# A change to a kernel

A Trainium2 kernel in Tile for eight cores. Each change is traced through the code before it is run; then its result is given, and at the end why.

## The inputs

From the reference program:

~~~python
kernel_name = 'mk_flamingo_gated_d1_seqx_r4_fb8cf6'
~~~

The reference program's inputs, by name, type and shape, before any split over the cores:

~~~text
x: bfloat16 [16, 256, 512]
ctx_2048: bfloat16 [16, 256, 512]
g_xattn: bfloat16 [1]
g_ffn: bfloat16 [1]
L0_xattn_ssm_kernel: bfloat16 [32, 512]
L0_xattn_D: bfloat16 [32]
L0_ffn_conv_w: bfloat16 [512, 2]
L0_ffn_Wq: bfloat16 [512, 256]
L0_ffn_Wk: bfloat16 [512, 256]
L0_ffn_Wv: bfloat16 [512, 512]
L0_ffn_Wg: bfloat16 [512, 512]
L0_ffn_router_w: bfloat16 [16, 32, 2]
L0_ffn_Wout: bfloat16 [512, 512]
~~~

## The kernel

This version passes the check below.

~~~python
import numpy as np
import concourse.bass as bass
import concourse.tile as tile
from concourse import mybir
F32 = mybir.dt.float32
I32 = mybir.dt.int32
BF16 = mybir.dt.bfloat16
F16 = mybir.dt.float16
ACT = mybir.ActivationFunctionType
ALU = mybir.AluOpType
AX = mybir.AxisListType
P = 128
L = 512
NH = 4
NB = 16
EPS = 1e-5
ORDER = (1, 2, 3, 0)
def input_shard_spec():
    core = ("core_a", "core_b", "hbm")
    return {
        "x": (None, core, None),
        "ctx_2048": (None, core, None),
        "L0_xattn_ssm_kernel": (core, None),
        "L0_xattn_D": (core,),
    }
def _consts():
    p = np.arange(P)
    b = p % NB
    j = p // NB
    eye = np.eye(P, dtype=np.float32)
    same = j[:, None] == j[None, :]
    mask = (same & (b[:, None] <= b[None, :])).astype(np.float32)
    tri = (p[::-1, None] <= p[None, :]).astype(np.float32)
    blk = p[:, None] // 32 == p[None, :] // 32
    cen = eye - blk.astype(np.float32) / 32.0
    sel = (p[:, None] // 32 == np.arange(4)[None, :]).astype(np.float32)
    inv = 1.0 / 10000.0 ** (np.arange(0, 16, 2, dtype=np.float32) / 16.0)
    ang = b[:, None].astype(np.float32) * inv[None, :]
    cos, sin = np.cos(ang), np.sin(ang)
    cc = np.concatenate([cos, cos], 1)
    ss = np.concatenate([-sin, sin], 1)
    lp1 = (b[:, None] + 1).astype(np.float32)
    return np.concatenate([eye, eye, tri, mask, cen, cc, ss, sel, -sel, lp1, eye[::-1]], 1).astype(np.float16)
C_TRI, C_MASK, C_CEN, C_CC, C_SS, C_SEL, C_LP, C_FLIP = 256, 384, 512, 640, 656, 672, 680, 681
def kernel(tc, ins, outs):
    nc = tc.nc
    x, ctx = ins["x"], ins["ctx_2048"]
    out = outs[0]
    cst = _consts()
    NC_ = cst.shape[1]
    ctab = nc.inline_tensor(cst)
    kpad = nc.dram_tensor("kpad", [1, 2 * P], BF16)
    with tc.tile_pool(name="const", bufs=1) as cp, \
            tc.tile_pool(name="work", bufs=2) as wp, \
            tc.tile_pool(name="small", bufs=3) as sp, \
            tc.tile_pool(name="psx", bufs=1, space=bass.MemoryType.PSUM) as px:
        def bank(tag, bufs, dt=F32, n=512):
            return px.tile([P, n], dt, tag=tag, bufs=bufs, name=tag)
        ctx_sb = cp.tile([P, NH, L], BF16, name="ctx_sb")
        x_sb = cp.tile([P, NH, L], BF16, name="x_sb")
        zer = cp.tile([1, P], BF16, name="zer")
        cb = cp.tile([P, NC_], F16, name="cb")
        toep = cp.tile([P, NH, L], F16, name="toep")
        toepr = cp.tile([P, NH, L], BF16, name="toepr")
        dvec = cp.tile([P, NH], BF16, name="dvec")
        gv = cp.tile([P, 2], BF16, name="gv")
        wqk = cp.tile([P, 4, 512], BF16, name="wqk")
        wv = cp.tile([P, 4, 512], BF16, name="wv")
        wg = cp.tile([P, 4, 512], BF16, name="wg")
        wo = cp.tile([P, 4, 512], BF16, name="wo")
        cw = cp.tile([P, 4, 2], BF16, name="cw")
        rwc = cp.tile([P, 4, 2], BF16, name="rwc")
        ka = ins["L0_xattn_ssm_kernel"][:, :]
        kp = kpad[:, :]
        def row_view(t, h, n=1):
            return t[:, 8 * h:8 * h + 8, :].rearrange("b j l -> j b l")
        def load_w(eng, dst, name):
            eng.dma_start(out=dst, in_=ins[name][:, :].rearrange("(t p) n -> p t n", p=P))
        def load_toep(eng, h):
            if h:
                src = bass.AP(ka.tensor, ka.offset + h * L - (P - 1), [[1, P], [1, L]])
                eng.dma_start(out=toepr[:, h, :], in_=src)
            else:
                eng.dma_start(out=toepr[:, h, P:], in_=bass.AP(ka.tensor, ka.offset + 1, [[1, P], [1, L - P]]))
                eng.dma_start(out=toepr[:, h, 0:P], in_=bass.AP(kp.tensor, kp.offset + 1, [[1, P], [1, P]]))
        h0 = ORDER[0]
        nc.sync.dma_start(out=cb[:], in_=ctab[:, :])
        nc.scalar.dma_start(out=ctx_sb[:, h0, :], in_=row_view(ctx, h0))
        load_toep(nc.sync, h0)
        nc.scalar.dma_start(out=x_sb[:, h0, :], in_=row_view(x, h0))
        nc.gpsimd.dma_start(out=gv[:, 0:1], in_=ins["g_xattn"][:].partition_broadcast(P))
        nc.gpsimd.dma_start(out=dvec[:], in_=ins["L0_xattn_D"][:].partition_broadcast(P))
        nc.gpsimd.dma_start(out=gv[:, 1:2], in_=ins["g_ffn"][:].partition_broadcast(P))
        nc.gpsimd.memset(zer[:], 0.0)
        nc.gpsimd.dma_start(out=kp[:, 0:P], in_=zer[:])
        nc.gpsimd.dma_start(out=kp[:, P:2 * P], in_=ka[0:1, 0:P])
        load_w(nc.sync, wv[:], "L0_ffn_Wv")
        nc.sync.dma_start(out=rwc[:], in_=ins["L0_ffn_router_w"][:, :, :].rearrange("(t a) d r -> (a d) t r", a=4))
        nc.sync.dma_start(out=cw[:], in_=ins["L0_ffn_conv_w"][:, :].rearrange("(t p) k -> p t k", p=P))
        for h in ORDER[1:]:
            nc.sync.dma_start(out=x_sb[:, h, :], in_=row_view(x, h))
            nc.sync.dma_start(out=ctx_sb[:, h, :], in_=row_view(ctx, h))
            load_toep(nc.sync, h)
        load_w(nc.sync, wqk[:, :, 0:256], "L0_ffn_Wq")
        load_w(nc.sync, wqk[:, :, 256:512], "L0_ffn_Wk")
        load_w(nc.sync, wg[:], "L0_ffn_Wg")
        load_w(nc.sync, wo[:], "L0_ffn_Wout")
        identb = cp.tile([P, P], BF16, name="identb")
        nc.vector.tensor_copy(identb[:], cb[:, 0:P])
        ieye = cb[:, 0:256]
        ident = cb[:, 0:128]
        tri = cb[:, C_TRI:C_TRI + P]
        maskb = cb[:, C_MASK:C_MASK + P]
        ccb = cb[:, C_CC:C_CC + 16]
        ssb = cb[:, C_SS:C_SS + 16]
        lp1 = cp.tile([P, 1], F32, name="lp1")
        nc.gpsimd.tensor_copy(lp1[:], cb[:, C_LP:C_LP + 1])
        dvf = cp.tile([P, NH], F32, name="dvf")
        nc.gpsimd.tensor_copy(dvf[:], dvec[:])
        tg = cp.tile([P, 2], F32, name="tg")
        nc.scalar.activation(tg[:], gv[:], ACT.Tanh)
        xtp = [cp.tile([P, 4, 8, 17], F16, name="xtp%d" % c) for c in range(NH)]
        for c in range(NH):
            nc.gpsimd.memset(xtp[c][:, :, :, 0:1], 0.0)
        def rsqrt(v, n):
            i = sp.tile([P, n], I32, name="nwi%d" % n)
            nc.vector.tensor_scalar(i[:], v.bitcast(I32), 1, None, ALU.logical_shift_right)
            y = sp.tile([P, n], F32, name="nwy%d" % n)
            nc.vector.tensor_scalar(y[:].bitcast(I32), i[:], -1, 0x5F3759DF, ALU.mult, ALU.add)
            a = sp.tile([P, n], F32, name="nwa%d" % n)
            for _ in range(3):
                nc.vector.tensor_tensor(a[:], y[:], y[:], ALU.mult)
                nc.vector.scalar_tensor_tensor(a[:], a[:], -0.5, v, ALU.mult, ALU.mult)
                nc.vector.scalar_tensor_tensor(y[:], a[:], 1.5, y[:], ALU.add, ALU.mult)
            return y
        qn = cp.tile([P, 4, NH, L], F16, name="qn")
        def lnx(hs):
            n = len(hs)
            mv = sp.tile([P, n, 2], F32, name="mv%d" % n)
            for i, h in enumerate(hs):
                st = sp.tile([P, 6], F32, name="st")
                nc.vector.bn_stats(st[:], x_sb[:, h, :])
                nc.vector.bn_aggr(mv[:, i, :], st[:])
            ve = sp.tile([P, n], F32, name="ve%d" % n)
            nc.vector.tensor_scalar(ve[:], mv[:, :, 1], EPS, None, ALU.add)
            rs = rsqrt(ve[:], n)
            nc.vector.tensor_scalar(rs[:], rs[:], tg[:, 0:1], None, ALU.mult)
            for i, h in enumerate(hs):
                nc.vector.tensor_scalar(qn[:, 0, h, :], x_sb[:, h, :], mv[:, i, 0:1], rs[:, i:i + 1], ALU.subtract, ALU.mult)
        def rot_pe(h):
            for d in range(1, 4):
                rp = bank("m", 4)
                nc.tensor.matmul(rp[:], ieye[:, 16 * d:16 * d + P], qn[:, 0, h, :], start=True, stop=True)
                nc.scalar.copy(qn[:, d, h, :], rp[:])
        def rot_dma(h):
            for d in range(1, 4):
                k = 16 * d
                nc.sync.dma_start(out=qn[0:P - k, d, h, :], in_=qn[k:P, 0, h, :])
                nc.sync.dma_start(out=qn[P - k:P, d, h, :], in_=qn[0:k, 0, h, :])
        def toeplitz(h, eng):
            t0 = wp.tile([P, P], F16, name="t0")
            nc.vector.tensor_tensor(t0[:], toepr[:, h, 0:P], tri, ALU.mult)
            nc.vector.scalar_tensor_tensor(toep[:, h, 0:P], cb[:, C_FLIP:C_FLIP + P], dvf[:, h:h + 1], t0[:], ALU.mult, ALU.add)
            eng(toep[:, h, P:L], toepr[:, h, P:L])
        cwf = cp.tile([P, 4, 2], F32, name="cwf")
        dg = cp.tile([P, 2, 4, P], F16, name="dg")
        def prep_conv():
            nc.gpsimd.tensor_copy(cwf[:], cw[:])
            for k in range(2):
                for t in range(4):
                    nc.gpsimd.tensor_scalar(dg[:, k, t, :], ident, cwf[:, t, k:k + 1], None, ALU.mult)
        w2 = cp.tile([P, 2, 4, 16], F16, name="w2")
        wvc = cp.tile([P, 4, 512], F16, name="wvc")
        cenb = cp.tile([P, P], BF16, name="cenb")
        rsel = cp.tile([P, 4, 2, 4], BF16, name="rsel")
        wvT = cp.tile([P, 4, 512], BF16, name="wvT")
        def prep_v():
            nc.gpsimd.tensor_copy(cenb[:], cb[:, C_CEN:C_CEN + P])
            nc.gpsimd.tensor_tensor(rsel[:], rwc[:].unsqueeze(3).to_broadcast([P, 4, 2, 4]),
                                    cb[:, C_SEL:C_SEL + 8].rearrange("p (r a) -> p r a", r=2).unsqueeze(1).to_broadcast([P, 4, 2, 4]), ALU.mult)
            for u in range(4):
                tp = bank("m", 4, BF16, 512)
                for t in range(4):
                    nc.tensor.transpose(tp[:, P * t:P * t + P], wv[:, t, P * u:P * u + P], identb[:])
                nc.scalar.copy(wvT[:, u, :], tp[:])
            yield
            w2p = bank("t", 1)
            for t in range(4):
                wp_ = bank("m", 4)
                for u in range(4):
                    lhs = wvT[:, u, P * t:P * t + P]
                    nc.tensor.matmul(wp_[:, P * u:P * u + P], lhs, cenb[:], start=True, stop=True)
                    for r in range(2):
                        nc.tensor.matmul(w2p[:, 16 * t + 4 * u:16 * t + 4 * u + 4], lhs, rsel[:, u, r, :], start=(r == 0), stop=(r == 1))
                nc.scalar.copy(wvc[:, t, :], wp_[:])
            w2v = w2p[:, 0:64].rearrange("p (t a) -> p t a", t=4)
            nc.vector.tensor_copy(w2[:, 0], w2v)
            nc.vector.tensor_tensor(w2[:, 1], w2v, w2[:, 0], ALU.subtract)
            yield
        every = cp.tile([P, NH, 8, 512], BF16, name="every")
        xs = {}
        def xattn(h):
            cr = wp.tile([P, L], BF16, name="cr")
            ca = ctx_sb[:, h, :]
            back = bass.AP(ca.tensor, ca.offset + P - 1, [list(ca.ap[0]), [P, 4], [-1, P]])
            (nc.vector if h == h0 else nc.gpsimd).tensor_copy(cr[:].rearrange("p (k c) -> p k c", k=4), back)
            if h != h0:
                yield
            tp = bank("y", 2, BF16, 1024)
            tpv = tp[:, 0:768].rearrange("p (k c) -> p k c", k=4)
            for k in range(4):
                src = cr[:, P * k:P * k + P]
                nc.tensor.transpose(tpv[:, k, 0:128], src, identb[:])
                nc.tensor.transpose(tpv[:, k, 128:192], src, identb[:, 0:64])
            cT = wp.tile([P, 4, 192], F16, name="cT")
            nc.scalar.copy(cT[:], tpv)
            kv = wp.tile([P, 5, 4, P], F16, name="kv")
            for d in range(5):
                eng = nc.gpsimd if d >= 3 and h != h0 else nc.vector
                eng.tensor_tensor(kv[:, d, :, :], cT[:, :, 0:P], cT[:, :, 16 * d:16 * d + P], ALU.mult)
            yield
            acc = bank("acc", 1)
            nc.tensor.matmul(acc[:], identb[:], x_sb[:, h, :], start=True, stop=False)
            pend = []
            def reduce(last):
                for i, (d, z) in enumerate(pend):
                    nc.tensor.matmul(acc[:], ieye[:, P - 16 * d:2 * P - 16 * d] if d else ident, z[:],
                                     start=False, stop=(last and i == len(pend) - 1))
                pend.clear()
            for d in range(5):
                y = bank("y", 2)
                for k in range(4):
                    nc.tensor.matmul(y[:, P * k:L], kv[:, d, k, :], toep[:, h, 0:L - P * k], start=(k == 0), stop=(k == 3))
                ysb = wp.tile([P, L], F16, name="ysb", bufs=3)
                nc.scalar.copy(ysb[:], y[:])
                reduce(False)
                z = wp.tile([P, L], F16, name="z", bufs=4)
                nc.vector.tensor_tensor(z[:], ysb[:], qn[:, 0, h, :], ALU.mult)
                pend.append((d, z))
                if 1 <= d <= 3:
                    z2 = wp.tile([P, L], F16, name="z2", bufs=3)
                    nc.vector.tensor_tensor(z2[:], ysb[:], qn[:, d, h, :], ALU.mult)
                    pend.append((0, z2))
                yield
            reduce(True)
            x1 = wp.tile([P, L], F16, name="x1", bufs=4)
            nc.scalar.copy(x1[:], acc[:])
            s6 = sp.tile([P, 6], F32, name="s6")
            m2 = sp.tile([P, 2], F32, name="m2")
            nc.vector.bn_stats(s6[:], acc[:])
            nc.vector.bn_aggr(m2[:], s6[:])
            v1 = sp.tile([P, 1], F32, name="v1")
            nc.vector.tensor_scalar(v1[:], m2[:, 1:2], EPS, None, ALU.add)
            r1 = rsqrt(v1[:], 1)
            nb = sp.tile([P, 1], F32, name="nb")
            nc.vector.scalar_tensor_tensor(nb[:], m2[:, 0:1], -1.0, r1[:], ALU.mult, ALU.mult)
            xn = wp.tile([P, L], F16, name="xn", bufs=4)
            nc.scalar.activation(xn[:], acc[:], ACT.Identity, bias=nb[:], scale=r1[:])
            xs[h] = (x1, xn)
            yield
        def ffn(c, cc):
            x1, xn = xs[c]
            xt = bank("t", 1, F16, 1024)
            for t in range(4):
                nc.tensor.transpose(xt[:, P * t:P * t + P], xn[:, P * t:P * t + P], ident)
            xp = xtp[c]
            nc.scalar.copy(xp[:, :, :, 1:17], xt[:, 0:512].rearrange("p (t j b) -> p t j b", t=4, j=8))
            yield
            hps = bank("m", 4)
            for t in range(4):
                sl = slice(P * t, P * t + P)
                nc.tensor.matmul(hps[:, sl], dg[:, 1, t, :], xp[:, t, :, 1:17], start=True, stop=False)
                nc.tensor.matmul(hps[:, sl], dg[:, 0, t, :], xp[:, t, :, 0:16], start=False, stop=True)
            hT = wp.tile([P, 4, P], F16, name="hT")
            nc.scalar.activation(hT[:].rearrange("p t n -> p (t n)"), hps[:], ACT.Silu)
            yield
            dps = bank("m", 4)
            for t in range(4):
                for e in range(2):
                    nc.tensor.matmul(dps[:, 0:16], hT[:, t, :], w2[:, e, t, :], start=(t == 0 and e == 0), stop=(t == 3 and e == 1))
            qkps = bank("m", 4)
            for t in range(4):
                nc.tensor.matmul(qkps[:], hT[:, t, :], wqk[:, t, :], start=(t == 0), stop=(t == 3))
            sgn = sp.tile([P, 16], F16, name="sgn")
            nc.vector.tensor_scalar(sgn[:], dps[:, 0:16], 0.0, 2.0, ALU.is_ge, ALU.mult)
            nc.vector.tensor_scalar(sgn[:], sgn[:], -1.0, None, ALU.add)
            th = sp.tile([P, 16], F32, name="th")
            nc.scalar.activation(th[:], dps[:, 0:16], ACT.Tanh, scale=0.5)
            qk = wp.tile([P, 512], F16, name="qk")
            nc.scalar.activation(qk[:, 0:256], qkps[:, 0:256], ACT.Silu)
            nc.scalar.copy(qk[:, 256:512], qkps[:, 256:512])
            yield
            nc.tensor.matmul(dps[:, 32:48], maskb, sgn[:], start=True, stop=True)
            gps = bank("m", 4)
            for t in range(4):
                nc.tensor.matmul(gps[:], hT[:, t, :], wg[:, t, :], start=(t == 0), stop=(t == 3))
            m1 = wp.tile([P, 512], F16, name="m1")
            mm2 = wp.tile([P, 512], F16, name="mm2")
            nc.gpsimd.tensor_tensor(m1[:].rearrange("p (h f) -> p h f", f=16),
                                    qk[:].rearrange("p (h f) -> p h f", f=16),
                                    ccb.unsqueeze(1).to_broadcast([P, 32, 16]), ALU.mult)
            q4 = qk[:].rearrange("p (h s f) -> p h s f", s=2, f=8)
            m4 = mm2[:].rearrange("p (h s f) -> p h s f", s=2, f=8)
            nc.vector.tensor_tensor(m4[:, :, 0, :], q4[:, :, 1, :], ssb[:, 0:8].unsqueeze(1).to_broadcast([P, 32, 8]), ALU.mult)
            nc.vector.tensor_tensor(m4[:, :, 1, :], q4[:, :, 0, :], ssb[:, 8:16].unsqueeze(1).to_broadcast([P, 32, 8]), ALU.mult)
            nsc = sp.tile([P, 16], F32, name="nsc")
            nc.vector.tensor_tensor(nsc[:], dps[:, 32:48], sgn[:], ALU.mult)
            qk2 = wp.tile([P, 32, 2, 16], F16, name="qk2")
            nc.vector.tensor_tensor(qk2[:, :, 0, :], m1[:].rearrange("p (h f) -> p h f", f=16),
                                    mm2[:].rearrange("p (h f) -> p h f", f=16), ALU.add)
            for i in range(2):
                nc.vector.tensor_tensor(qk2[:, 16 * i:16 * i + 16, 1, :], qk2[:, 16 * i:16 * i + 16, 0, :],
                                        sgn[:].unsqueeze(2).to_broadcast([P, 16, 16]), ALU.mult)
            gsb = wp.tile([P, 512], F16, name="gsb")
            nc.scalar.activation(gsb[:], gps[:], ACT.Silu)
            yield
            vps = bank("m", 4)
            for t in range(4):
                nc.tensor.matmul(vps[:], hT[:, t, :], wvc[:, t, :], start=(t == 0), stop=(t == 3))
            vsb = wp.tile([P, 512], F16, name="vsb")
            nc.scalar.copy(vsb[:], vps[:])
            qkf = qk2[:].rearrange("p h s f -> p (h s f)")
            qkT = wp.tile([P, 2, 4, P], F16, name="qkT")
            tq = bank("t", 1, F16, 1024)
            for i in range(2):
                for g in range(4):
                    nc.tensor.transpose(tq[:, 512 * i + P * g:512 * i + P * g + P], qkf[:, 512 * i + P * g:512 * i + P * g + P], ident)
            nc.scalar.copy(qkT[:].rearrange("p i g n -> p (i g n)"), tq[:])
            nc.vector.tensor_tensor(th[:], th[:], sgn[:], ALU.mult)
            nc.vector.tensor_scalar(th[:], th[:], 1.0, None, ALU.add)
            rt = sp.tile([P, 16], F32, name="rt")
            nc.vector.reciprocal(rt[:], th[:])
            wgt = sp.tile([P, 16], F32, name="wgt")
            nc.vector.scalar_tensor_tensor(wgt[:], nsc[:], lp1[:], rt[:], ALU.add, ALU.mult)
            ep2 = sp.tile([P, 16], F32, name="ep2")
            nc.vector.scalar_tensor_tensor(ep2[:], wgt[:], 64.0 * EPS, wgt[:], ALU.mult, ALU.mult)
            yield
            ss = wp.tile([P, 4, 4, P], BF16, name="ss")
            for r0 in (0, 2):
                spb = [bank("m", 4) for r in range(2)]
                for g in range(4):
                    for i in range(2):
                        r = r0 + i
                        nc.tensor.matmul(spb[i][:, P * g:P * g + P], qkT[32 * r:32 * r + 32, 1, g, :],
                                         qkT[32 * r:32 * r + 32, 0, g, :], start=True, stop=True)
                for i in range(2):
                    nc.vector.tensor_tensor(ss[:, r0 + i, :, :], spb[i][:].rearrange("p (g n) -> p g n", g=4),
                                            maskb.unsqueeze(1).to_broadcast([P, 4, P]), ALU.mult)
                yield
            ops = bank("m", 4)
            for r in range(4):
                for g in range(4):
                    hd = 4 * g + r
                    nc.tensor.matmul(ops[:, 32 * hd:32 * hd + 32], ss[:, r, g, :], vsb[:, 32 * hd:32 * hd + 32], start=True, stop=True)
            sq = wp.tile([P, 512], F32, name="sq")
            nc.scalar.activation(sq[:], ops[:], ACT.Square)
            og = wp.tile([P, 512], F32, name="og")
            nc.vector.tensor_tensor(og[:], ops[:], gsb[:], ALU.mult)
            vr = sp.tile([P, 16], F32, name="vr")
            nc.vector.tensor_reduce(vr[:], sq[:].rearrange("p (h d) -> p h d", d=32), AX.X, ALU.add)
            nc.vector.scalar_tensor_tensor(vr[:], vr[:], 1.0 / 32.0, ep2[:], ALU.mult, ALU.add)
            ro = rsqrt(vr[:], 16)
            nc.vector.tensor_scalar(ro[:], ro[:], tg[:, 1:2], None, ALU.mult)
            go = wp.tile([P, 512], F16, name="go")
            nc.vector.tensor_tensor(go[:].rearrange("p (h d) -> p h d", d=32), og[:].rearrange("p (h d) -> p h d", d=32),
                                    ro[:].unsqueeze(2).to_broadcast([P, 16, 32]), ALU.mult)
            yield
            gt = bank("t", 1, F16, 1024)
            for t in range(4):
                nc.tensor.transpose(gt[:, P * t:P * t + P], go[:, P * t:P * t + P], ident)
            goT = wp.tile([P, 4, P], F16, name="goT")
            nc.scalar.copy(goT[:].rearrange("p t n -> p (t n)"), gt[:, 0:512])
            yield
            fps = bank("m", 4)
            nc.tensor.matmul(fps[:], ident, x1[:], start=True, stop=False)
            for t in range(4):
                nc.tensor.matmul(fps[:], goT[:, t, :], wo[:, t, :], start=False, stop=(t == 3))
            mine = wp.tile([P, 512], BF16, name="mine")
            nc.scalar.copy(mine[:], fps[:])
            ev = every[:, c, :, :]
            recv = cc.sems[ORDER.index(c)]
            inc = cc.remote_dma_broadcast_einops(ev, mine[:], remote_sem=recv, repeat="R p f -> S p R f")
            cc.wait_inc(recv, inc, acquire=[ev])
            for r in range(8):
                nc.sync.dma_start(out=row_view(out, 4 * r + c), in_=every[:, c, r, :])
            yield
        with tc.collective(replica_groups=[list(range(8))], shared_outs=[every[:]], sems=NH) as cc:
            gens = {("x", h): xattn(h) for h in ORDER}
            pv = prep_v()
            toeplitz(h0, nc.vector.tensor_copy)
            next(gens[("x", h0)])
            lnx([h0])
            next(gens[("x", h0)])
            rot_pe(h0)
            next(pv)
            next(gens[("x", h0)])
            prep_conv()
            next(pv)
            X, G = 10.0, 2.0
            DX, DF = 1.4, (0.0, 1.0, 2.2, 3.8, 6.0, 8.5, 9.5, 11.5, 14.5, 16.0)
            ev = []
            def extra(i):
                def f():
                    h = ORDER[i]
                    lnx([h])
                    rot_dma(h)
                    toeplitz(h, nc.gpsimd.tensor_copy)
                return f
            for i, h in enumerate(ORDER):
                for k in range(7):
                    if i or k > 2:
                        ev.append((i * X + k * DX, 0, ("x", h)))
                if i:
                    ev.append((i * X - 2.5, 0, ("x", h)))
                for k in range(10):
                    ev.append((i * X + 7 * DX + 0.8 + DF[k], 1, ("f", h)))
                if i:
                    ev.append((i * X - 6.0, -1, extra(i)))
            ev.sort(key=lambda e: e[:2])
            for _, _, key in ev:
                if callable(key):
                    key()
                    continue
                if key not in gens:
                    gens[key] = ffn(key[1], cc)
                next(gens[key])
~~~

## The check

Each version is built for the chip and then run in the instruction-level simulator with its race detector on. The run must end, and the outputs must be finite and agree with the reference within bounds. A version can fail by a data race, a semaphore race, a deadlock, NaN or inf, wrong values, a read of memory that it has not written, or a refusal by the build. The simulator fills memory that was never written with NaN and refuses most reads of bytes that still belong to an earlier tile. Tile gives a tile its slot at its first write; tiles of one tag take their slots in the order in which the code first writes them, while other ready work may be reordered; a deadlock over slots is found when the kernel is built.

## Change 1, to the kernel above

~~~diff
--- before.py
+++ after.py
@@ -1,3 +1,4 @@
+import ml_dtypes
 import numpy as np
 import concourse.bass as bass
 import concourse.tile as tile
@@ -30,6 +31,7 @@
     eye = np.eye(P, dtype=np.float32)
     same = j[:, None] == j[None, :]
     mask = (same & (b[:, None] <= b[None, :])).astype(np.float32)
+    mask64 = np.concatenate([mask[:64, :64], mask[64:, 64:]], 0)
     tri = (p[::-1, None] <= p[None, :]).astype(np.float32)
     blk = p[:, None] // 32 == p[None, :] // 32
     cen = eye - blk.astype(np.float32) / 32.0
@@ -40,8 +42,8 @@
     cc = np.concatenate([cos, cos], 1)
     ss = np.concatenate([-sin, sin], 1)
     lp1 = (b[:, None] + 1).astype(np.float32)
-    return np.concatenate([eye, eye, tri, mask, cen, cc, ss, sel, -sel, lp1, eye[::-1]], 1).astype(np.float16)
-C_TRI, C_MASK, C_CEN, C_CC, C_SS, C_SEL, C_LP, C_FLIP = 256, 384, 512, 640, 656, 672, 680, 681
+    return np.concatenate([eye, eye, tri, mask, cen, cc, ss, sel, -sel, lp1, eye[::-1], mask64], 1).astype(np.float16)
+C_TRI, C_MASK, C_CEN, C_CC, C_SS, C_SEL, C_LP, C_FLIP, C_M64 = 256, 384, 512, 640, 656, 672, 680, 681, 809
 def kernel(tc, ins, outs):
     nc = tc.nc
     x, ctx = ins["x"], ins["ctx_2048"]
@@ -49,6 +51,7 @@
     cst = _consts()
     NC_ = cst.shape[1]
     ctab = nc.inline_tensor(cst)
+    itab = nc.inline_tensor(np.eye(P, dtype=np.float32).astype(ml_dtypes.bfloat16))
     kpad = nc.dram_tensor("kpad", [1, 2 * P], BF16)
     with tc.tile_pool(name="const", bufs=1) as cp, \
             tc.tile_pool(name="work", bufs=2) as wp, \
@@ -84,51 +87,62 @@
                 eng.dma_start(out=toepr[:, h, P:], in_=bass.AP(ka.tensor, ka.offset + 1, [[1, P], [1, L - P]]))
                 eng.dma_start(out=toepr[:, h, 0:P], in_=bass.AP(kp.tensor, kp.offset + 1, [[1, P], [1, P]]))
         h0 = ORDER[0]
-        nc.sync.dma_start(out=cb[:], in_=ctab[:, :])
+        identb = cp.tile([P, P], BF16, name="identb")
         nc.scalar.dma_start(out=ctx_sb[:, h0, :], in_=row_view(ctx, h0))
+        nc.sync.dma_start(out=identb[:], in_=itab[:, :])
         load_toep(nc.sync, h0)
         nc.scalar.dma_start(out=x_sb[:, h0, :], in_=row_view(x, h0))
+        nc.sync.dma_start(out=cb[:], in_=ctab[:, :])
+        nc.gpsimd.dma_start(out=dvec[:], in_=ins["L0_xattn_D"][:].partition_broadcast(P))
         nc.gpsimd.dma_start(out=gv[:, 0:1], in_=ins["g_xattn"][:].partition_broadcast(P))
-        nc.gpsimd.dma_start(out=dvec[:], in_=ins["L0_xattn_D"][:].partition_broadcast(P))
         nc.gpsimd.dma_start(out=gv[:, 1:2], in_=ins["g_ffn"][:].partition_broadcast(P))
         nc.gpsimd.memset(zer[:], 0.0)
         nc.gpsimd.dma_start(out=kp[:, 0:P], in_=zer[:])
         nc.gpsimd.dma_start(out=kp[:, P:2 * P], in_=ka[0:1, 0:P])
         load_w(nc.sync, wv[:], "L0_ffn_Wv")
+        h = ORDER[1]
+        nc.sync.dma_start(out=ctx_sb[:, h, :], in_=row_view(ctx, h))
+        nc.sync.dma_start(out=x_sb[:, h, :], in_=row_view(x, h))
+        load_toep(nc.sync, h)
         nc.sync.dma_start(out=rwc[:], in_=ins["L0_ffn_router_w"][:, :, :].rearrange("(t a) d r -> (a d) t r", a=4))
         nc.sync.dma_start(out=cw[:], in_=ins["L0_ffn_conv_w"][:, :].rearrange("(t p) k -> p t k", p=P))
-        for h in ORDER[1:]:
-            nc.sync.dma_start(out=x_sb[:, h, :], in_=row_view(x, h))
-            nc.sync.dma_start(out=ctx_sb[:, h, :], in_=row_view(ctx, h))
-            load_toep(nc.sync, h)
         load_w(nc.sync, wqk[:, :, 0:256], "L0_ffn_Wq")
         load_w(nc.sync, wqk[:, :, 256:512], "L0_ffn_Wk")
         load_w(nc.sync, wg[:], "L0_ffn_Wg")
+        for h in ORDER[2:]:
+            nc.sync.dma_start(out=ctx_sb[:, h, :], in_=row_view(ctx, h))
+            nc.sync.dma_start(out=x_sb[:, h, :], in_=row_view(x, h))
+            load_toep(nc.sync, h)
         load_w(nc.sync, wo[:], "L0_ffn_Wout")
-        identb = cp.tile([P, P], BF16, name="identb")
-        nc.vector.tensor_copy(identb[:], cb[:, 0:P])
         ieye = cb[:, 0:256]
         ident = cb[:, 0:128]
         tri = cb[:, C_TRI:C_TRI + P]
         maskb = cb[:, C_MASK:C_MASK + P]
+        mask64 = cb[:, C_M64:C_M64 + 64]
+        mhalf = cp.tile([P, 16], F32, name="mhalf")
+        nc.gpsimd.memset(mhalf[:], -0.5)
         ccb = cb[:, C_CC:C_CC + 16]
         ssb = cb[:, C_SS:C_SS + 16]
         lp1 = cp.tile([P, 1], F32, name="lp1")
         nc.gpsimd.tensor_copy(lp1[:], cb[:, C_LP:C_LP + 1])
         dvf = cp.tile([P, NH], F32, name="dvf")
-        nc.gpsimd.tensor_copy(dvf[:], dvec[:])
+        nc.vector.tensor_copy(dvf[:], dvec[:])
         tg = cp.tile([P, 2], F32, name="tg")
         nc.scalar.activation(tg[:], gv[:], ACT.Tanh)
         xtp = [cp.tile([P, 4, 8, 17], F16, name="xtp%d" % c) for c in range(NH)]
         for c in range(NH):
             nc.gpsimd.memset(xtp[c][:, :, :, 0:1], 0.0)
-        def rsqrt(v, n):
+        def rsqrt(v, n, pool=False):
+            if pool:
+                y = sp.tile([P, n], F32, name="nwp%d" % n)
+                nc.gpsimd.tensor_tensor(y[:], v, mhalf[:, 0:n], ALU.pow)
+                return y
             i = sp.tile([P, n], I32, name="nwi%d" % n)
             nc.vector.tensor_scalar(i[:], v.bitcast(I32), 1, None, ALU.logical_shift_right)
             y = sp.tile([P, n], F32, name="nwy%d" % n)
             nc.vector.tensor_scalar(y[:].bitcast(I32), i[:], -1, 0x5F3759DF, ALU.mult, ALU.add)
             a = sp.tile([P, n], F32, name="nwa%d" % n)
-            for _ in range(3):
+            for _ in range(2):
                 nc.vector.tensor_tensor(a[:], y[:], y[:], ALU.mult)
                 nc.vector.scalar_tensor_tensor(a[:], a[:], -0.5, v, ALU.mult, ALU.mult)
                 nc.vector.scalar_tensor_tensor(y[:], a[:], 1.5, y[:], ALU.add, ALU.mult)
@@ -143,7 +157,7 @@
                 nc.vector.bn_aggr(mv[:, i, :], st[:])
             ve = sp.tile([P, n], F32, name="ve%d" % n)
             nc.vector.tensor_scalar(ve[:], mv[:, :, 1], EPS, None, ALU.add)
-            rs = rsqrt(ve[:], n)
+            rs = rsqrt(ve[:], n, hs[0] != h0)
             nc.vector.tensor_scalar(rs[:], rs[:], tg[:, 0:1], None, ALU.mult)
             for i, h in enumerate(hs):
                 nc.vector.tensor_scalar(qn[:, 0, h, :], x_sb[:, h, :], mv[:, i, 0:1], rs[:, i:i + 1], ALU.subtract, ALU.mult)
@@ -183,7 +197,7 @@
                 for t in range(4):
                     nc.tensor.transpose(tp[:, P * t:P * t + P], wv[:, t, P * u:P * u + P], identb[:])
                 nc.scalar.copy(wvT[:, u, :], tp[:])
-            yield
+                yield
             w2p = bank("t", 1)
             for t in range(4):
                 wp_ = bank("m", 4)
@@ -193,11 +207,14 @@
                     for r in range(2):
                         nc.tensor.matmul(w2p[:, 16 * t + 4 * u:16 * t + 4 * u + 4], lhs, rsel[:, u, r, :], start=(r == 0), stop=(r == 1))
                 nc.scalar.copy(wvc[:, t, :], wp_[:])
+                if t < 3:
+                    yield
             w2v = w2p[:, 0:64].rearrange("p (t a) -> p t a", t=4)
             nc.vector.tensor_copy(w2[:, 0], w2v)
             nc.vector.tensor_tensor(w2[:, 1], w2v, w2[:, 0], ALU.subtract)
             yield
-        every = cp.tile([P, NH, 8, 512], BF16, name="every")
+        every = {c: [cp.tile([P, 8, w], BF16, name="every%d_%d" % (c, i)) for i in range(512 // w)]
+                 for c in ORDER for w in (256 if c == ORDER[-1] else 512,)}
         xs = {}
         def xattn(h):
             cr = wp.tile([P, L], BF16, name="cr")
@@ -227,21 +244,26 @@
                     nc.tensor.matmul(acc[:], ieye[:, P - 16 * d:2 * P - 16 * d] if d else ident, z[:],
                                      start=False, stop=(last and i == len(pend) - 1))
                 pend.clear()
+            ysbs = {}
+            def gate(d):
+                z = wp.tile([P, L], F16, name="z", bufs=4)
+                nc.vector.tensor_tensor(z[:], ysbs[d][:], qn[:, 0, h, :], ALU.mult)
+                pend.append((d, z))
+                if 1 <= d <= 3:
+                    z2 = wp.tile([P, L], F16, name="z2", bufs=3)
+                    nc.vector.tensor_tensor(z2[:], ysbs[d][:], qn[:, d, h, :], ALU.mult)
+                    pend.append((0, z2))
             for d in range(5):
                 y = bank("y", 2)
                 for k in range(4):
                     nc.tensor.matmul(y[:, P * k:L], kv[:, d, k, :], toep[:, h, 0:L - P * k], start=(k == 0), stop=(k == 3))
-                ysb = wp.tile([P, L], F16, name="ysb", bufs=3)
-                nc.scalar.copy(ysb[:], y[:])
+                ysbs[d] = wp.tile([P, L], F16, name="ysb", bufs=4)
+                nc.scalar.copy(ysbs[d][:], y[:])
                 reduce(False)
-                z = wp.tile([P, L], F16, name="z", bufs=4)
-                nc.vector.tensor_tensor(z[:], ysb[:], qn[:, 0, h, :], ALU.mult)
-                pend.append((d, z))
-                if 1 <= d <= 3:
-                    z2 = wp.tile([P, L], F16, name="z2", bufs=3)
-                    nc.vector.tensor_tensor(z2[:], ysb[:], qn[:, d, h, :], ALU.mult)
-                    pend.append((0, z2))
+                if d:
+                    gate(d - 1)
                 yield
+            gate(4)
             reduce(True)
             x1 = wp.tile([P, L], F16, name="x1", bufs=4)
             nc.scalar.copy(x1[:], acc[:])
@@ -251,7 +273,7 @@
             nc.vector.bn_aggr(m2[:], s6[:])
             v1 = sp.tile([P, 1], F32, name="v1")
             nc.vector.tensor_scalar(v1[:], m2[:, 1:2], EPS, None, ALU.add)
-            r1 = rsqrt(v1[:], 1)
+            r1 = rsqrt(v1[:], 1, True)
             nb = sp.tile([P, 1], F32, name="nb")
             nc.vector.scalar_tensor_tensor(nb[:], m2[:, 0:1], -1.0, r1[:], ALU.mult, ALU.mult)
             xn = wp.tile([P, L], F16, name="xn", bufs=4)
@@ -326,41 +348,49 @@
                 for g in range(4):
                     nc.tensor.transpose(tq[:, 512 * i + P * g:512 * i + P * g + P], qkf[:, 512 * i + P * g:512 * i + P * g + P], ident)
             nc.scalar.copy(qkT[:].rearrange("p i g n -> p (i g n)"), tq[:])
-            nc.vector.tensor_tensor(th[:], th[:], sgn[:], ALU.mult)
-            nc.vector.tensor_scalar(th[:], th[:], 1.0, None, ALU.add)
-            rt = sp.tile([P, 16], F32, name="rt")
-            nc.vector.reciprocal(rt[:], th[:])
-            wgt = sp.tile([P, 16], F32, name="wgt")
-            nc.vector.scalar_tensor_tensor(wgt[:], nsc[:], lp1[:], rt[:], ALU.add, ALU.mult)
-            ep2 = sp.tile([P, 16], F32, name="ep2")
-            nc.vector.scalar_tensor_tensor(ep2[:], wgt[:], 64.0 * EPS, wgt[:], ALU.mult, ALU.mult)
-            yield
-            ss = wp.tile([P, 4, 4, P], BF16, name="ss")
+            ta = sp.tile([P, 16], F32, name="ta")
+            nc.gpsimd.tensor_tensor(ta[:], th[:], sgn[:], ALU.mult)
+            nc.gpsimd.tensor_scalar(ta[:], ta[:], 1.0, None, ALU.add)
+            ta2 = sp.tile([P, 16], F32, name="ta2")
+            nc.gpsimd.tensor_tensor(ta2[:], ta[:], ta[:], ALU.mult)
+            tat = sp.tile([P, 16], F32, name="tat")
+            nc.gpsimd.tensor_scalar(tat[:], ta[:], tg[:, 1:2], None, ALU.mult)
+            tb = sp.tile([P, 16], F32, name="tb")
+            nc.gpsimd.tensor_scalar(tb[:], nsc[:], lp1[:], 8.0 * EPS ** 0.5, ALU.add, ALU.mult)
+            tb2 = sp.tile([P, 16], F32, name="tb2")
+            nc.gpsimd.tensor_tensor(tb2[:], tb[:], tb[:], ALU.mult)
+            yield
+            ss = wp.tile([P, 4, 4, 64], BF16, name="ss")
             for r0 in (0, 2):
                 spb = [bank("m", 4) for r in range(2)]
                 for g in range(4):
-                    for i in range(2):
-                        r = r0 + i
-                        nc.tensor.matmul(spb[i][:, P * g:P * g + P], qkT[32 * r:32 * r + 32, 1, g, :],
-                                         qkT[32 * r:32 * r + 32, 0, g, :], start=True, stop=True)
+                    for a in range(2):
+                        for i in range(2):
+                            r = r0 + i
+                            sl = slice(64 * a, 64 * a + 64)
+                            nc.tensor.matmul(spb[i][sl, 64 * g:64 * g + 64], qkT[32 * r:32 * r + 32, 1, g, sl],
+                                             qkT[32 * r:32 * r + 32, 0, g, sl], start=True, stop=True)
                 for i in range(2):
-                    nc.vector.tensor_tensor(ss[:, r0 + i, :, :], spb[i][:].rearrange("p (g n) -> p g n", g=4),
-                                            maskb.unsqueeze(1).to_broadcast([P, 4, P]), ALU.mult)
+                    nc.vector.tensor_tensor(ss[:, r0 + i, :, :], spb[i][:, 0:256].rearrange("p (g n) -> p g n", g=4),
+                                            mask64.unsqueeze(1).to_broadcast([P, 4, 64]), ALU.mult)
                 yield
             ops = bank("m", 4)
             for r in range(4):
                 for g in range(4):
                     hd = 4 * g + r
-                    nc.tensor.matmul(ops[:, 32 * hd:32 * hd + 32], ss[:, r, g, :], vsb[:, 32 * hd:32 * hd + 32], start=True, stop=True)
+                    for a in range(2):
+                        sl = slice(64 * a, 64 * a + 64)
+                        nc.tensor.matmul(ops[sl, 32 * hd:32 * hd + 32], ss[sl, r, g, :], vsb[sl, 32 * hd:32 * hd + 32], start=True, stop=True)
             sq = wp.tile([P, 512], F32, name="sq")
             nc.scalar.activation(sq[:], ops[:], ACT.Square)
             og = wp.tile([P, 512], F32, name="og")
             nc.vector.tensor_tensor(og[:], ops[:], gsb[:], ALU.mult)
             vr = sp.tile([P, 16], F32, name="vr")
             nc.vector.tensor_reduce(vr[:], sq[:].rearrange("p (h d) -> p h d", d=32), AX.X, ALU.add)
-            nc.vector.scalar_tensor_tensor(vr[:], vr[:], 1.0 / 32.0, ep2[:], ALU.mult, ALU.add)
-            ro = rsqrt(vr[:], 16)
-            nc.vector.tensor_scalar(ro[:], ro[:], tg[:, 1:2], None, ALU.mult)
+            nc.vector.scalar_tensor_tensor(vr[:], vr[:], 1.0 / 32.0, ta2[:], ALU.mult, ALU.mult)
+            nc.vector.tensor_tensor(vr[:], vr[:], tb2[:], ALU.add)
+            ro = rsqrt(vr[:], 16, c != ORDER[-1])
+            nc.vector.tensor_tensor(ro[:], ro[:], tat[:], ALU.mult)
             go = wp.tile([P, 512], F16, name="go")
             nc.vector.tensor_tensor(go[:].rearrange("p (h d) -> p h d", d=32), og[:].rearrange("p (h d) -> p h d", d=32),
                                     ro[:].unsqueeze(2).to_broadcast([P, 16, 32]), ALU.mult)
@@ -376,29 +406,29 @@
             for t in range(4):
                 nc.tensor.matmul(fps[:], goT[:, t, :], wo[:, t, :], start=False, stop=(t == 3))
             mine = wp.tile([P, 512], BF16, name="mine")
-            nc.scalar.copy(mine[:], fps[:])
-            ev = every[:, c, :, :]
-            recv = cc.sems[ORDER.index(c)]
-            inc = cc.remote_dma_broadcast_einops(ev, mine[:], remote_sem=recv, repeat="R p f -> S p R f")
-            cc.wait_inc(recv, inc, acquire=[ev])
-            for r in range(8):
-                nc.sync.dma_start(out=row_view(out, 4 * r + c), in_=every[:, c, r, :])
-            yield
-        with tc.collective(replica_groups=[list(range(8))], shared_outs=[every[:]], sems=NH) as cc:
+            w = 256 if c == ORDER[-1] else 512
+            for i in range(512 // w):
+                sl = slice(i * w, i * w + w)
+                nc.scalar.copy(mine[:, sl], fps[:, sl])
+                ev = every[c][i]
+                recv = cc.sems[ORDER.index(c) + i]
+                inc = cc.remote_dma_broadcast_einops(ev[:], mine[:, sl], remote_sem=recv, repeat="R p f -> S p R f")
+                cc.wait_inc(recv, inc, acquire=[ev[:]])
+                for r in range(8):
+                    nc.sync.dma_start(out=row_view(out, 4 * r + c)[:, :, sl], in_=ev[:, r, :])
+            yield
+        with tc.collective(replica_groups=[list(range(8))], shared_outs=[e[:] for c in ORDER for e in every[c]], sems=NH + 1) as cc:
             gens = {("x", h): xattn(h) for h in ORDER}
             pv = prep_v()
+            next(gens[("x", h0)])
             toeplitz(h0, nc.vector.tensor_copy)
             next(gens[("x", h0)])
             lnx([h0])
-            next(gens[("x", h0)])
             rot_pe(h0)
-            next(pv)
-            next(gens[("x", h0)])
             prep_conv()
-            next(pv)
-            X, G = 10.0, 2.0
-            DX, DF = 1.4, (0.0, 1.0, 2.2, 3.8, 6.0, 8.5, 9.5, 11.5, 14.5, 16.0)
-            ev = []
+            X = 12.0
+            DX, DF = 1.5, (0.0, 1.2, 2.4, 4.2, 6.4, 8.4, 9.4, 11.0, 14.6, 16.0)
+            ev = [(1.5 + 1.4 * k, 2, "prep_v") for k in range(8)]
             def extra(i):
                 def f():
                     h = ORDER[i]
@@ -408,7 +438,7 @@
                 return f
             for i, h in enumerate(ORDER):
                 for k in range(7):
-                    if i or k > 2:
+                    if i or k > 1:
                         ev.append((i * X + k * DX, 0, ("x", h)))
                 if i:
                     ev.append((i * X - 2.5, 0, ("x", h)))
@@ -421,6 +451,9 @@
                 if callable(key):
                     key()
                     continue
+                if key == "prep_v":
+                    next(pv)
+                    continue
                 if key not in gens:
                     gens[key] = ffn(key[1], cc)
                 next(gens[key])
~~~

### Trace

1. Hunks in order.
- `_consts` appends `mask64`; `C_M64 = 809`.
- `itab` is a bf16 inline table, and `identb` is now loaded by DMA.
- Input loads are reordered; `dvf` is copied on vector; `mhalf` is a new [P,16] F32 tile.
- `rsqrt` gains a gpsimd `pow` path and drops to two Newton rounds; `lnx` selects the path.
- `prep_v` yields more often.
- `every` becomes five tiles.
- xattn delays the gating by one step through `gate`; `ysb` gets 4 slots.
- ffn replaces `rt`, `wgt`, `ep2` by `ta`, `ta2`, `tat`, `tb`, `tb2` on gpsimd.
- Scores and output matmuls are split into 64-row halves; `ss` shrinks.
- The send is split in two for c=0; `sems=NH + 1`.
- The event schedule changes.

2. Table offsets. Widths are 128×5 = 640, then cc 16 (656), ss 16 (672), sel 4 and -sel 4 (680), lp1 1 (681), flip 128 (809), mask64 64, ending at 873. `C_M64` is 809, which agrees. `mask64` stacks two [64,64] blocks into [128,64], so the concatenation along axis 1 has equal row counts.

3. Loads. Is each tile written before its reader in code order? `identb` is declared before its DMA, and that DMA precedes the transposes. For h=0, last in ORDER, `load_toep` reads `kp`. Both kp writes come earlier in the code and the DRAM tensor is tracked. ORDER[1] and ORDER[2:] together cover 2, 3, 0. Nothing lost its load.

4. `rsqrt` with pool. `mhalf` is filled by `nc.gpsimd.memset(mhalf[:], -0.5)` before any use. The operands `ve`, `v1` and `vr` are SBUF F32 tiles, so gpsimd never touches PSUM. The Trainium skill does not say whether `ALU.pow` is accepted in a GpSimd tensor_tensor, so a residual risk stays here. The inputs are positive: variance plus EPS, or a sum of squares. Two Newton rounds from the magic seed leave about 5e-6 relative error, far below the F16 rounding that follows.

5. `prep_v`. The u loop yields four times, t = 0, 1, 2 yield three, and the end yields once: eight. `ev` holds eight "prep_v" entries, so no StopIteration. The last is at 1.5 + 1.4·7, and ffn k=0 of i=0 is at 10.5 + 0.8. Both are nominally 11.3. If ffn came first, `xt` would have to wait for the single "t" slot, since `w2p` still has writes to come. In doubles 1.4·7 is 9.799999999999999, so the sum falls just under 11.3, while 10.5 + 0.8 rounds just above; prep_v sorts first. Even reversed, the t=3 work needs only "m" and does not wait for `xt`. `w2` and `wvc` are therefore written before ffn k=2 (13.7) and k=4 read them.

6. xattn trips. h0 has 7 yields: two explicit `next` calls plus k=2..6, five events, make seven. Other heads have 8: the one at i·12−2.5 plus seven. d=0 writes ysbs[0] and has no gate. d=1 runs `reduce(False)` on an empty list, then gate(0). d=2 reduces (0,z), then gate(1) appends two. d=4 gates 3. After the loop gate(4) is appended and `reduce(True)` issues (3,z), (0,z2), (4,z), with stop on the last. All eight products reach `acc`, each once, after the start=True identity matmul. At most two ysb tiles are pending against 4 slots.
For h0, gate(0) runs in the k=2 event, after `lnx([h0])` and `rot_pe(h0)`. `toeplitz(h0)` precedes the second next, where `toep` is first read. For i=1, `extra` sits at 6.0 and its x events start at 9.5, so qn and toep are written first. The previous head ends at 9.0, so the `acc` bank is not interleaved.

7. Norm algebra. Old: (v/32 + 64·EPS·(s/t)²)^-½ · g, with t = 1 + th·sgn and s = nsc + lp1. New: (v/32·t² + (8·√EPS·s)²)^-½ · t · g. Since t ≥ 1, factoring t² from the root gives the same value. `tat` carries tg, and `tb` uses add then mult in that order. All of `th`, `sgn`, `nsc`, `tg`, `lp1` are in SBUF. Three slots per tag cover the span from k=4 to k=7, since the next ffn reaches k=4 twelve units later.

8. Scores. lhsT is 32 partitions × 64 columns and rhs 32 × 64; the output is `spb[i][sl, 64 * g:64 * g + 64]`, 64 partitions starting at 0 or 64. The mask is block diagonal in 16s, so nothing crosses a 64 boundary and the dropped blocks were zero. Columns 0:256 are written on all 128 partitions and `spb[i][:, 0:256]` is read, so no unwritten PSUM is read. Each bank i sees only row tile r0+i, and two column tiles of one row tile may share a bank.

9. Output matmuls. `ss[sl, r, g, :]` is 64×64, `vsb[sl, ...]` 64×32, output `ops[sl, ...]`. Row tile 0 writes partitions 0–63 and row tile 64 writes 64–127 of the same bank. Does that collide? The Trainium skill's PSUM page quotes AWS that different row tiles may not use one bank at the same time, yet the collision it measured between row tiles was within one bank × quadrant, and it finds different quadrants of a bank clean for pairs of engines. Here the quadrants {0,1} and {2,3} are disjoint. The concern is reduced but not fully removed. start=True clears bits only in the written quadrants, and no group accumulates. Every one of 512 columns on both halves is written.

10. Send. For c=0, w is 256: tiles `every0_0` and `every0_1` of [P,8,256], with sems 3+0 and 3+1; other heads use 0, 1, 2. Five semaphores for five sends, none shared. `yield` stands at the level of the `for i`, so ffn still has ten yields for ten DF entries. `acquire=[ev[:]]` orders the eight stores, and the `[:, :, sl]` slices cover 0:512. `shared_outs` lists all five tiles.

11. Space and slots. `every` totals the same 32 KiB; `ss` saves 4 KiB over two slots; ysb adds 1 KiB and the small tiles a few hundred bytes, so usage falls. PSUM tags are unchanged at 8 banks: m 4, y 2, t 1, acc 1. With X=12, k=8 (14.6) and k=9 (16.0) of one head fall among k=2 (14.4) and k=3 (16.2) of the next. `dps` then holds one "m" slot while qkps, fps and gps pass through the other three. `gt` and `xt` are each consumed in their own stage. No cycle appears.

12. Weighing. No definite fault was found. The riskiest access is the pair of row tiles into `ops`, closed by `sl = slice(64 * a, 64 * a + 64)` giving disjoint quadrants; next comes gpsimd `pow`, where a build refusal is possible. The forecast is a pass, with a bank conflict or refusal as the alternatives.

Verdict before the run: it passes the check (chance of passing: 72 in 100).

### Result

The version passed the check.

## Why change 1 passed

A near version read memory that it had not written, or went out of bounds:

~~~text
concourse.bass_interp.WorkerFailure: Worker process crashed during simulation: 1 (exit code 1), 2 (exit code 1), 3 (exit code 1), 4 (exit code 1), 5 (exit code 1), 6 (exit code 1), 7 (exit code 1), 8 (exit code 1)
Worker 1 raised RuntimeError: Attempt to read data for sbuf tensor qn_167 (id: 29) accessed memory that's uninitialized
(The other workers' errors are in this exception's `raised`, and on stderr.)
~~~

From that version to this one:

~~~diff
--- before.py
+++ after.py
@@ -245,19 +245,24 @@
                                      start=False, stop=(last and i == len(pend) - 1))
                 pend.clear()
+            ysbs = {}
+            def gate(d):
+                z = wp.tile([P, L], F16, name="z", bufs=4)
+                nc.vector.tensor_tensor(z[:], ysbs[d][:], qn[:, 0, h, :], ALU.mult)
+                pend.append((d, z))
+                if 1 <= d <= 3:
+                    z2 = wp.tile([P, L], F16, name="z2", bufs=3)
+                    nc.vector.tensor_tensor(z2[:], ysbs[d][:], qn[:, d, h, :], ALU.mult)
+                    pend.append((0, z2))
             for d in range(5):
                 y = bank("y", 2)
                 for k in range(4):
                     nc.tensor.matmul(y[:, P * k:L], kv[:, d, k, :], toep[:, h, 0:L - P * k], start=(k == 0), stop=(k == 3))
-                ysb = wp.tile([P, L], F16, name="ysb", bufs=3)
-                nc.scalar.copy(ysb[:], y[:])
+                ysbs[d] = wp.tile([P, L], F16, name="ysb", bufs=4)
+                nc.scalar.copy(ysbs[d][:], y[:])
                 reduce(False)
-                z = wp.tile([P, L], F16, name="z", bufs=4)
-                nc.vector.tensor_tensor(z[:], ysb[:], qn[:, 0, h, :], ALU.mult)
-                pend.append((d, z))
-                if 1 <= d <= 3:
-                    z2 = wp.tile([P, L], F16, name="z2", bufs=3)
-                    nc.vector.tensor_tensor(z2[:], ysb[:], qn[:, d, h, :], ALU.mult)
-                    pend.append((0, z2))
+                if d:
+                    gate(d - 1)
                 yield
+            gate(4)
             reduce(True)
             x1 = wp.tile([P, L], F16, name="x1", bufs=4)
~~~

The schedule now runs the second `next(gens[("x", h0)])` before `lnx([h0])` and `rot_pe(h0)`. That call executes the d=0 trip of the loop, and only `lnx` writes `qn[:, 0, h0, :]`. Tile derives dependencies from code order, so a multiply by `qn` issued in that trip has no writer to wait for.

The line that keeps it right is `if d: gate(d - 1)`. At d=0 only the `y` matmuls, `nc.scalar.copy(ysbs[d][:], y[:])` and an empty `reduce(False)` run. `gate(0)` comes in the d=1 trip, at the k=2 event (time 3.0), after `lnx` and `rot_pe`; `gate(1)`, which also reads `qn[:, 1, h0, :]`, is later still. The trailing `gate(4)` supplies the last product.

The near version still multiplied `ysb` by `qn[:, 0, h, :]` inside the same trip, so d=0 read `qn` before `lnx([h0])`. Its message, a read of uninitialized `qn_167`, fits that; it names no instruction, but in that version this multiply is the only read of `qn` that the code places before its writer. The starting kernel had the same in-trip multiply, protected by `lnx([h0])` standing before the second `next`.

The deciding rule, no read of unwritten memory, comes from the check and the message; the order comes from the code.

The trace in hindsight. The forecast was right. Step 6 decided it: "gate(0) runs in the k=2 event, after `lnx([h0])` and `rot_pe(h0)`", which is exactly what the near version lacked. Step 12 ranked the row tiles of `ops` as riskiest and did not return to `qn`, the access that the near run shows to be fragile. Step 5's reversed order, where t=3 "does not wait for `xt`", rests on a guess about the scheduler, but that order does not occur. The pass settles that the build accepts `ALU.pow` on gpsimd and that the checker accepts two row tiles in disjoint quadrants of one bank; behaviour on a chip was not run.

To carry over. When a producer such as `lnx` is moved after a generator's `next`, list what the code up to that `yield` reads, and check that every consumer of the producer's tile has moved past it as well.
